# A change to a kernel

A Trainium2 kernel in raw Bass. Each change is traced through the code before it is run; then its result is given, and at the end why.

## The inputs

From the reference program:

~~~python
kernel_name = 'mk_flamingo_gated_d2_seqx_r4_2f54d1'
~~~

The reference program's inputs, by name, type and shape:

~~~text
x: float32 [8, 256, 512]
ctx_2048: float32 [8, 256, 512]
mask_Bx1xSxS_fk0: float32 [8, 1, 256, 256]
g_xattn: float32 [2]
g_ffn: float32 [2]
L0_ffn_gate_w: float32 [64, 512]
L0_ffn_w_gate: float32 [64, 352, 512]
L0_ffn_w_up: float32 [64, 352, 512]
L0_ffn_w_down: float32 [64, 512, 352]
L0_ffn_sh_gate: float32 [704, 512]
L0_ffn_sh_up: float32 [704, 512]
L0_ffn_sh_down: float32 [512, 704]
L1_xattn_Wq: float32 [512, 512]
L1_xattn_Wk: float32 [512, 512]
L1_xattn_Wv: float32 [512, 512]
L1_xattn_Wo: float32 [512, 512]
L1_xattn_gate: float32 [1, 32, 1, 1]
L1_ffn_router_weight: float32 [8, 512]
L1_ffn_router_bias: float32 [8]
L1_ffn_gate_up_proj: float32 [8, 512, 1024]
L1_ffn_gate_up_proj_bias: float32 [8, 1024]
L1_ffn_down_proj: float32 [8, 512, 512]
L1_ffn_down_proj_bias: float32 [8, 512]
~~~

## The kernel

This version passes the check below. Parts that the changes do not touch are left out, as marked.

~~~python
import concourse.bass as bass
from concourse import mybir
from contextlib import ExitStack
F32 = mybir.dt.float32
U32 = mybir.dt.uint32
F32R = mybir.dt.float32r
ALU = mybir.AluOpType
ACT = mybir.ActivationFunctionType
AX = mybir.AxisListType
ds = bass.ds
P = 128
B, S, D = 8, 256, 512
T = B * S
TT = T // P
ST = S // P
DC = D // P
EPS = 1e-5
E0, K0, F0 = 64, 6, 352
CAP = 2 * ((T * K0 + E0 - 1) // E0)
CT = CAP // P
SLOTS = E0 * CAP
ZROWS = 4
# ... lines 23 to 27 left out
NTOK = 512
NH, HD = 32, 16
E1, I1, K1 = 8, 512, 2
JT = 3
JC = JT * P
NJ = 2 * (((T * K1 - E1) // JC + E1 + 1) // 2)
FJ = (T * K1 // JC) - 1
MJ = (T + JC - 1) // JC
LIMIT, ALPHA = 7.0, 1.702
# ... lines 37 to 40 left out
        self.eng, self.sem, self.base, self.steps, self.n = eng, sem, base, steps, 0
# ... lines 42 to 52 left out
class Phase:
    def __init__(self, nc, ctx, prefix):
        self.nc, self.ctx, self.prefix, self.held = nc, ctx, prefix, []
        ctx.callback(self.clear)
    def sb(self, name, shape, dt=F32):
        return self.ctx.enter_context(self.nc.sbuf_tensor(self.prefix + name, shape, dt))
    def ps(self, name, shape):
        return self.ctx.enter_context(self.nc.psum_tensor(self.prefix + name, shape, F32))
    def sem(self, name):
        sem = self.nc.alloc_semaphore(name=self.prefix + name)
        self.held.append(sem)
        return sem
    def sems(self, names):
        return [self.sem(n) for n in names.split()]
    def clear(self):
        if not self.held:
            return
        self.nc.clear_and_free_semaphores(self.held)
        self.nc.all_engine_barrier()
def row(x, i):
    return x[:, ds(i, 1), :].rearrange("p o d -> p (o d)")
# ... lines 74 to 86 left out
        ph = Phase(nc, ctx, "i_")
        raw = ph.sb("raw", [P, 4])
        const_in, = ph.sems("const_in")
        block = ctx.enter_context(nc.Block())
        @block.sync
        def _(sp):
            sp.dma_start(t.ident[:, :], d["ident"]).then_inc(const_in, 16)
            sp.dma_start(t.before[:, :], d["before"]).then_inc(const_in, 16)
            sp.dma_start(raw[:, :], d["gates"]).then_inc(const_in, 16)
            sp.dma_start(t.x[:, :, :], d["x"].rearrange("b (t p) d -> p (b t) d", p=P)).then_inc(const_in, 16)
            sp.wait_ge(const_in, 64)
        @block.vector
        def _(dve):
            dve.memset(t.ones[:, :], 1.0)
            dve.memset(t.minus_half[:, :], -0.5)
        @block.scalar
        def _(act):
            act.wait_ge(const_in, 64)
            act.activation(t.gates[:, :], raw[:, :], ACT.Tanh)
def zero_slots(eng, t, d, n):
    slots = d["slots"].rearrange("(n p r) d -> n p (r d)", p=P, r=ZROWS)
# ... lines 108 to 111 left out
        ph = Phase(nc, ctx, "a_")
# ... lines 113 to 125 left out
        stats_ready, rstd_ready, q_ready, score_ready, bias_ready, prob_ready = ph.sems(
            "stats_ready rstd_ready q_ready score_ready bias_ready prob_ready")
        ctx_scaled, out_ready, x_added, batch_done, dve_step, pool_step, zero_ready = ph.sems(
            "ctx_scaled out_ready x_added batch_done dve_step pool_step zero_ready")
        block = ctx.enter_context(nc.Block())
        @block.sync
        def _(sp):
            with sp.Fori(0, B // 2) as j:
                for p in range(2):
                    b = 2 * j + p
                    sp.wait_ge(batch_done, b + 1)
                    sp.dma_start(cn[p][:, :, :], d["ctx"][ds(b, 1), :, :].rearrange("o (t p) d -> p (o t) d", p=P)).then_inc(ctx_in[p], 16)
                    sp.dma_start(ct[p][:, :, :], d["ctx_t"][ds(b, 1), :, :].rearrange("o (c p) s -> p (o c) s", p=P)).then_inc(ctx_in[p], 16)
        @block.gpsimd
        def _(pool):
            pool.sem_inc(batch_done, 2)
            pool.memset(t.zero[:, :], 0.0).then_inc(zero_ready, 1)
            pool.wait_ge(stats_ready, 1)
            row_rstd(pool, Serial(pool, pool_step, 0, 2), t)
            pool.sem_inc(rstd_ready, 1)
# ... lines 146 to 176 left out
        def _(act):
            act.wait_ge(zero_ready, 1)
            with act.Fori(0, B // 2) as j:
                for p in range(2):
                    b = 2 * j + p
                    act.wait_ge(ctx_in[p], 32 * (j + 1))
                    for k in range(ZA // B):
                        zero_slots(act, t, d, ZA // B * b + k)
                    act.wait_ge(batch_done, b + 1)
                    for e in range(DC):
                        act.wait_ge(bias_ready, DC * b + e + 1)
                        act.activation(prob[p][:, e, :], score[e][:, :], ACT.Exp, bias=nb[p][:, e:e + 1], scale=scale,
                                       accum_out=ssum[p][:, e:e + 1]).then_inc(prob_ready, 1)
# ... lines 190 to 208 left out
def transposed_tile(pe, psum, src, t):
    for c in range(DC):
        mm = pe.transpose(psum[:, c * P:(c + 1) * P], src[:, c * P:(c + 1) * P], t.ident[:, :])
    return mm
# ... lines 213 to 230 left out
def route_and_share(nc, t, d):
    W = E0 + 2
    NF = len(FTS)
    NS = NTOK // P
    with ExitStack() as ctx:
        ph = Phase(nc, ctx, "r_")
        t.xn = ph.sb("xn", [P, TT, D])
# ... lines 238 to 241 left out
        xns = [ph.sb(f"xns{p}", [P, D]) for p in range(2)]
        xts = [ph.sb(f"xts{p}", [P, D]) for p in range(2)]
        logit = ph.sb("logit", [P, TT, E0])
# ... lines 245 to 253 left out
        addr_f = ph.sb("addr_f", [P, TT, 8])
        rows = xns
        to = [ph.sb(f"to{p}", [P, 8], U32) for p in range(2)]
# ... lines 257 to 261 left out
        pg = [ph.ps(f"pg{p}", [P, NTOK]) for p in range(2)]
        pu = [ph.ps(f"pu{p}", [P, NTOK]) for p in range(2)]
        po = [ph.ps(f"po{p}", [P, D]) for p in range(2)]
        count = ph.ps("count", [P, TT, E0])
        tp, lg = pg, pu
        load = count[:, 0, :]
        router_in, weights_in, stats_ready, rstd_ready, xn_ready, xn_copied, tp_ready, xts_ready, xt_ready, logit_ready, logit_out = ph.sems(
            "router_in weights_in stats_ready rstd_ready xn_ready xn_copied tp_ready xts_ready xt_ready logit_ready logit_out")
        exp_asked, exp_ready, chosen_ready, counted, placed, loads_ready, routed, dve_step, pool_step = ph.sems(
            "exp_asked exp_ready chosen_ready counted placed loads_ready routed dve_step pool_step")
        addr_ready, staged, tiles_staged, gate_done, up_done, silu_ready, h_ready, out_done, x_added = ph.sems(
            "addr_ready staged tiles_staged gate_done up_done silu_ready h_ready out_done x_added")
        scattered = [ph.sem(f"scattered{p}") for p in range(2)]
        block = ctx.enter_context(nc.Block())
        def over(x):
            return x[:, :].unsqueeze(2).to_broadcast([P, TT, E0])
        @block.sync
        def _(sp):
            sp.dma_start(gate_wt[:, :, :], d["gate_wt"].rearrange("(c p) e -> p c e", p=P)).then_inc(router_in, 16)
            sp.dma_start(slot_base[:, :], d["slot_base"]).then_inc(router_in, 16)
            sp.dma_start(wg[:, :, :], d["sh_gate"].rearrange("(c p) f -> p c f", p=P)).then_inc(weights_in, 16)
            sp.dma_start(wu[:, :, :], d["sh_up"].rearrange("(c p) f -> p c f", p=P)).then_inc(weights_in, 16)
            for k, (f, n) in enumerate(FTS):
                sp.dma_start(wd[0:n, k, :], d["sh_down"][f:f + n, :]).then_inc(weights_in, 16)
            with sp.Fori(ZA, ZN) as n:
                zero_slots(sp, t, d, n)
# ... lines 288 to 312 left out
            def copy_tile(i, p):
                act.wait_ge(tp_ready, 2 + i + 1)
                act.wait_ge(xt_ready, i + 1)
                act.wait_ge(logit_ready, i + 1)
                act.activation(xts[p][:, :], tp[p][:, :], ACT.Copy).then_inc(xts_ready, 1)
            def copy_logits(i, p):
                act.wait_ge(logit_ready, 2 + i + 1)
                act.activation(row(logit, i), lg[p][:, 0:E0], ACT.Copy).then_inc(logit_out, 1)
# ... lines 321 to 429 left out
            def turn(i, p, first=False):
                pe.wait_ge(xn_ready, i + 1)
                if not first:
                    pe.wait_ge(xts_ready, i - 1)
                transposed_tile(pe, tp[p], xns[p], t).then_inc(tp_ready, 1)
            def logits(i, p, first=False):
                pe.wait_ge(xts_ready, i + 1)
                if not first:
                    pe.wait_ge(logit_out, i - 1)
                for c in range(DC):
                    mm = pe.matmul(lg[p][:, 0:E0], xts[p][:, c * P:(c + 1) * P], gate_wt[:, c, :], start=(c == 0), stop=(c == DC - 1))
                mm.then_inc(logit_ready, 1)
# ... lines 442 to 485 left out
def experts(nc, t, d):
    with ExitStack() as ctx:
        ph = Phase(nc, ctx, "e_")
        NF = len(FT0)
# ... lines 490 to 497 left out
        tp = [ph.ps(f"tp{p}", [P, D]) for p in range(2)]
        pg = [ph.ps(f"pg{p}", [P, D]) for p in range(2)]
        pu = [ph.ps(f"pu{p}", [P, D]) for p in range(2)]
        po = [ph.ps(f"po{p}", [P, D]) for p in range(2)]
        weights_in = [ph.sem(f"weights_in{p}") for p in range(2)]
        xs_in = [ph.sem(f"xs_in{p}") for p in range(2)]
        stored = [ph.sem(f"stored{p}") for p in range(2)]
        tp_ready, xt_ready, gate_done, up_done, silu_ready, h_ready, out_done, eo_ready = ph.sems(
            "tp_ready xt_ready gate_done up_done silu_ready h_ready out_done eo_ready")
        block = ctx.enter_context(nc.Block())
# ... lines 508 to 516 left out
        def _(sp):
            with sp.Fori(0, E0 // 2) as j:
                for p in range(2):
                    e = 2 * j + p
                    sp.wait_ge(out_done, CT * (e + 1))
                    sp.dma_start(wg[p][:, :, :], d["w_gate"][ds(e, 1), :, :, :].rearrange("o p c f -> (o p) c f")).then_inc(weights_in[p], 16)
                    sp.dma_start(wu[p][:, :, :], d["w_up"][ds(e, 1), :, :, :].rearrange("o p c f -> (o p) c f")).then_inc(weights_in[p], 16)
                    for k, (f, m) in enumerate(FT0):
                        sp.dma_start(wd[p][0:m, k, :], d["w_down"][ds(e, 1), f:f + m, :].rearrange("o f d -> (o f) d")).then_inc(weights_in[p], 16)
        @block.gpsimd
        def _(pool):
            pool.sem_inc(tp_ready, 2 * CT)
            with pool.Fori(0, E0 // 2) as j:
                for p in range(2):
                    e = 2 * j + p
                    def body(n):
                        pool.wait_ge(tp_ready, CT * (e + 1))
                        pool.dma_start(xs[p][:, 0:n, :], d["slots"][ds(e * CAP, n * P), :].rearrange("(s p) d -> p s d", p=P)).then_inc(xs_in[p], 16)
                    by_load(pool, e, body)
# ... lines 536 to 597 left out
        def _(pe):
# ... lines 599 to 607 left out
            def up(j, e, p):
                def body(n):
                    pe.wait_ge(weights_in[p], 16 * (2 + NF) * (j + 1))
                    pe.wait_ge(xt_ready, 2 + CT * (e + 1))
                    for k, (f, m) in enumerate(FT0):
# ... lines 613 to 618 left out
                        for c in range(DC):
                            mm = pe.matmul(pu[q][0:m, 0:n * P], wu[p][:, c, f:f + m], xt[p][:, c, 0:n * P], start=(c == 0), stop=(c == DC - 1))
                        mm.then_inc(up_done, 1)
                by_load(pe, e, body)
            def down(e, p):
                def body(n):
                    pe.wait_ge(h_ready, 2 + NF * (e + 1))
                    for s in range(n):
                        pe.wait_ge(eo_ready, CT * e + s + 1)
                        for k, (f, m) in enumerate(FT0):
                            mm = pe.matmul(po[(CT * p + s) % 2][:, :], h[p][0:m, k, s * P:(s + 1) * P], wd[p][0:m, k, :], start=(k == 0), stop=(k == NF - 1))
                        mm.then_inc(out_done, rest(n, s))
# ... lines 631 to 644 left out
def combine(nc, t, d, prefix, choices):
    with ExitStack() as ctx:
        ph = Phase(nc, ctx, prefix)
        addr_f = ph.sb("addr_f", [P, TT, 8])
        low = ph.sb("low", [P, TT, 8])
        frm = [ph.sb(f"frm{p}", [P, 8], U32) for p in range(2)]
        y = [ph.sb(f"y{p}", [P, choices, D]) for p in range(2)]
        addr_ready, staged, tiles_staged, y_used = ph.sems("addr_ready staged tiles_staged y_used")
        gathered = [ph.sem(f"gathered{p}") for p in range(2)]
        block = ctx.enter_context(nc.Block())
        @block.gpsimd
        def _(pool):
            pool.tensor_scalar(low[:, :, :], t.addr[:, :, :], 1.0, None, ALU.max).then_inc(addr_ready, 1)
            pool.wait_ge(addr_ready, 1)
            pool.tensor_scalar(addr_f[:, :, :], low[:, :, :], -1.0, None, ALU.add).then_inc(addr_ready, 1)
            pool.wait_ge(addr_ready, 2)
            with pool.Fori(0, TT // 2) as j:
                for p in range(2):
                    i = 2 * j + p
                    pool.wait_ge(y_used, choices * (i + 1))
                    pool.tensor_copy(frm[p][:, :], row(addr_f, i)).then_inc(staged, 1)
                    pool.wait_ge(staged, i + 1)
                    pool.sem_inc(tiles_staged, 1)
                    for k in range(choices):
                        pool.indirect_dma_start(out=y[p][:, k, :], out_offset=None, in_=d["slots"],
                                                in_offset=bass.IndirectOffsetOnAxis(ap=frm[p][:, k:k + 1], axis=0),
                                                bounds_check=SLOTS - 1, oob_is_err=False).then_inc(gathered[p], 16)
        @block.vector
        def _(dve):
            dve.sem_inc(y_used, 2 * choices)
            with dve.Fori(0, TT // 2) as j:
                for p in range(2):
                    i = 2 * j + p
                    dve.wait_ge(gathered[p], 16 * choices * (j + 1))
                    for k in range(choices):
                        xs = row(t.x, i)
# ... lines 681 to 687 stand in the diff
        t.weight = ph.sb("weight", [P, TT, K0])
        t.load = ph.sb("load", [P, E0], U32)
        with ExitStack() as inner:
            ph = Phase(nc, inner, "z_")
            t.zero = ph.sb("zero", [P, ZROWS * D])
            t.zeroed, = ph.sems("zeroed")
            layer0_attention(nc, t, d)
            route_and_share(nc, t, d)
        experts(nc, t, d)
        combine(nc, t, d, "c_", K0)
def layer1_attention(nc, t, d):
    NU = ST * NH // 2
    NM = NH // 8
    NG = NH // 4
    NP = 4
    LT = 3
    NR = 3 * NM * 4 // 2
    KT = 2 * ST
    SWAP = [i ^ (HD // 2) for i in range(32)]
    with ExitStack() as ctx:
        ph = Phase(nc, ctx, "q_")
# ... lines 709 to 722 left out
        xns = masked[:, :, :, :].rearrange("p a k s -> p a (k s)")
        top = ph.sb("top", [P, 4])
        ntop = [ph.sb(f"ntop{p}", [P, 4]) for p in range(2)]
        total = [ph.sb(f"total{p}", [P, 4]) for p in range(2)]
# ... lines 727 to 743 left out
        weights_in, ctx_in, mask_in, gates_ready, stats_ready, rstd_ready, xn_ready, xtp_ready, xt_ready = ph.sems(
            "weights_in ctx_in mask_in gates_ready stats_ready rstd_ready xn_ready xtp_ready xt_ready")
        q_done, k_done, ak_done, v_done, av_done, q_turned, k_turned, q_split, k_split, ak_high, ak_split, v_ready = ph.sems(
            "q_done k_done ak_done v_done av_done q_turned k_turned q_split k_split ak_high ak_split v_ready")
        rep_in, rep_ready, stack_done, stacked_act, stacked_dve = ph.sems("rep_in rep_ready stack_done stacked_act stacked_dve")
        score_ready, mask_used, top_ready, exp_ready, norm_ready, prob_ready, tps_ready, probt0_ready, probt1_ready, value_done = ph.sems(
            "score_ready mask_used top_ready exp_ready norm_ready prob_ready tps_ready probt0_ready probt1_ready value_done")
        ot_copied, out_ready, dve_step, pool_step, norm_seen, dve_seen = ph.sems("ot_copied out_ready dve_step pool_step norm_seen dve_seen")
        block = ctx.enter_context(nc.Block())
# ... lines 753 to 779 left out
        def _(pool):
            pool.wait_ge(stats_ready, 1)
            row_rstd(pool, Serial(pool, pool_step, 0, 2), t)
            pool.sem_inc(rstd_ready, 1)
            with pool.Fori(0, B) as b:
                for u in range(NU):
                    pool.wait_ge(norm_ready, b * NU + u + 1)
                    pool.sem_inc(norm_seen, 1)
                    for k in range(4):
                        half = prob[u % NP][:, k % 2, (k // 2) * S:(k // 2 + 1) * S]
                        pool.tensor_scalar(half, half, norm[u % 2][:, k:k + 1], 1.0, ALU.mult, ALU.mult).then_inc(prob_ready, 1)
# ... lines 791 to 919 left out
        def _(pe):
# ... lines 921 to 931 left out
            with pe.Fori(0, B) as b:
# ... lines 933 to 938 left out
                def stack(kind):
                    for c in range(8 * kind, 8 * kind + 8):
                        if c >= 4:
                            pe.wait_ge((stacked_act, stacked_dve)[c % 2], NR // 2 * b + c // 2 - 1)
                        _, m, a, _ = stack_tiles(c)
# ... lines 944 to 961 left out
                for i in range(NU + LT + 1):
                    if i < NU:
                        g, s, pr, pair = unit(i)
                        if i >= 2:
                            pe.wait_ge(exp_ready, 4 * (b * NU + i - 1))
                        for k in range(2):
                            mm = pe.matmul(score[i % 2][:, k, :], qs[64 * k:64 * k + 64, pair, s * P:(s + 1) * P], ks[64 * k:64 * k + 64, pair, :], start=True, stop=True)
                        mm.then_inc(score_ready, 1)
                    v = i - LT
                    if 0 <= v < NU:
# ... lines 972 to 975 left out
                        for k in range(2):
                            mm = transposed_tile(pe, tps[:, k, :], prob[v % NP][:, k, :], t)
                        mm.then_inc(tps_ready, 1)
                    v = i - LT - 1
                    if v >= 0 and v % 4 == 3:
# ... lines 981 to 985 left out
                        for n in range(KT):
                            for c in range(4):
                                mm = pe.matmul(ot[g % 2][32 * c:32 * c + HD, 0:S], vv[:, n, 4 * g + c, :], probt[g % 2][:, c, n, :], start=(n == 0), stop=(n == KT - 1))
                        mm.then_inc(value_done, 1)
                pe.wait_ge(ot_copied, NG * (b + 1))
                for s in range(ST):
                    for g in range(NG):
                        mm = pe.matmul(tps[:, s, :], ots[:, g, s * P:(s + 1) * P], wo[:, g, :], start=(g == 0), stop=(g == NG - 1))
                    mm.then_inc(out_ready, 1)
def moe1(nc, t, d):
    with ExitStack() as ctx:
# ... lines 997 to 1002 stand in the diff
            ph = Phase(nc, inner, "u_")
# ... lines 1004 to 1010 stand in the diff
        ph = Phase(nc, ctx, "w_")
# ... lines 1012 to 1018 stand in the diff
        xns = [ph.sb(f"xns{p}", [P, D]) for p in range(2)]
        xts = [ph.sb(f"xts{p}", [P, D]) for p in range(2)]
        logit = ph.sb("logit", [P, TT, W])
# ... lines 1022 to 1028 stand in the diff
        total = ph.sb("total", [P, TT])
        started = ph.sb("started", [P, E1, MJ])
        jobs_of = ph.sb("jobs_of", [P, E1])
        jobs_up_to = ph.sb("jobs_up_to", [P, E1, E1])
        job_end = ph.sb("job_end", [P, E1])
# ... lines 1034 to 1050 stand in the diff
        @block.sync
# ... lines 1052 to 1058 stand in the diff
        @block.gpsimd
        def _(pool):
            pool.sem_inc(xn_copied, 2)
            pool.wait_ge(stats_ready, 1)
            row_rstd(pool, Serial(pool, pool_step, 0, 2), t)
            pool.sem_inc(rstd_ready, 1)
            with pool.Fori(0, TT // 2) as j:
                for p in range(2):
                    i = 2 * j + p
                    pool.wait_ge(xn_ready, i + 1)
# ... lines 1069 to 1086 stand in the diff
            dve.sem_inc(stats_ready, 1)
            dve.wait_ge(rstd_ready, 1)
            with dve.Fori(0, TT // 2) as j:
                for p in range(2):
                    i = 2 * j + p
# ... lines 1092 to 1099 stand in the diff
            for i in range(TT):
                step(dve.max(top[:, i, :], logit[:, i, :]))
            dve.tensor_tensor(expd[:, :, :], logit[:, :, 0:E1], over(top[:, :, 0]), ALU.subtract).then_inc(exp_asked, 1)
            step(dve.memset(top[:, :, K1:8], FMIN))
# ... lines 1104 to 1107 left out
            for i in range(1, TT + 1):
                ins = dve.tensor_tensor(chosen_before[:, i, :], chosen_before[:, i - 1, :], chosen[:, i - 1, :], ALU.add)
                if i == TT:
                    ins.then_inc(chosen_ready, 1)
                else:
                    step(ins)
            dve.wait_ge(exp_ready, 1)
# ... lines 1115 to 1121 stand in the diff
            step(dve.reduce_sum(jobs_of[:, :], started[:, :, :], axis=AX.X))
            step(dve.tensor_tensor(jobs_up_to[:, :, :], jobs_of[:, :].unsqueeze(1).to_broadcast([P, E1, E1]), up_to[:, :, :], ALU.mult))
            step(dve.reduce_sum(job_end[:, :], jobs_up_to[:, :, :], axis=AX.X))
            step(dve.tensor_tensor(slot_base[:, :], job_end[:, :], jobs_of[:, :], ALU.subtract))
            step(dve.tensor_scalar(slot_base[:, :], slot_base[:, :], float(JC), 1.0, ALU.mult, ALU.add))
# ... lines 1127 to 1131 left out
            step(dve.tensor_tensor(job_counts[:, :], job_end[:, E1 - 1:E1].to_broadcast([P, NJ]), job_number[:, :], ALU.is_gt))
            step(dve.reduce_sum(total[:, 0:2], job_counts[:, :].rearrange("p (j two) -> p two j", two=2), axis=AX.X))
            step(dve.tensor_copy(t.jobs[:, 1:3], total[:, 0:2]))
            step(dve.tensor_tensor(place[:, :, :], count, slot_base[:, :].unsqueeze(1).to_broadcast([P, TT, E1]), ALU.add))
            step(dve.tensor_tensor(place[:, :, :], place[:, :, :], chosen[:, :, :], ALU.mult))
# ... lines 1137 to 1143 stand in the diff
                step(dve.tensor_tensor(taken[:, :, 0:E1], place[:, :, :], slot, ALU.is_equal))
# ... lines 1145 to 1191 stand in the diff
        xs = [ph.sb(f"xs{p}", [P, JT, D]) for p in range(2)]
        xt = [ph.sb(f"xt{p}", [P, DC, JC]) for p in range(2)]
        gate = [ph.sb(f"gate{p}", [P, JC]) for p in range(2)]
        sig = [ph.sb(f"sig{p}", [P, JC]) for p in range(2)]
        up0 = [ph.sb(f"up0{p}", [P, JC]) for p in range(2)]
        up1 = [ph.sb(f"up1{p}", [P, JC]) for p in range(2)]
        h = [ph.sb(f"h{p}", [P, NF, JC]) for p in range(2)]
        eo = [ph.sb(f"eo{p}", [P, JT, D]) for p in range(2)]
        tp = [ph.ps(f"tp{p}", [P, D]) for p in range(2)]
# ... lines 1201 to 1214 stand in the diff
        def expert_of(eng, job):
            return eng.value_load(t.job_expert[0:1, ds(job, 1)], min_val=0, max_val=E1 - 1)
        def slots_of(job):
# ... lines 1218 to 1230 stand in the diff
            with sp.Fori(1, NJ // 2) as j:
                for p in range(2):
                    job = 2 * j + p
                    with sp.If(n > job):
                        e = expert_of(sp, job)
                        sp.wait_ge(tp_ready, JT * (job - 1))
                        sp.dma_start(xs[p][:, :, :], slots_of(job)).then_inc(xs_in[p], 16)
                        sp.wait_ge(out_done, JT * (job - 1))
                        load_weights(e, p)
        @block.gpsimd
# ... lines 1241 to 1263 stand in the diff
                    act.activation(xt[p][:, :, s * P:(s + 1) * P], tp[(JT * p + s) % 2][:, :].rearrange("p (c s) -> p c s", c=DC),
                                   ACT.Copy).then_inc(xt_ready, 1)
            act.sem_inc(glu_ready, 2)
            copy_rows(0, 0)
            with act.Fori(0, NJ // 2) as j:
                for p in range(2):
                    job = 2 * j + p
                    with act.If(n > job):
                        for k in range(NF):
                            u = NF * job + k
                            act.wait_ge(gate_ready, u + 1)
                            act.wait_ge(glu_ready, u + 1)
                            act.activation(sig[k % 2][:, :], gate[k % 2][:, :], ACT.Sigmoid, scale=ALPHA).then_inc(sig_ready, 1)
                    with act.If(n > job + 1):
                        copy_rows(job + 1, 1 - p)
                    with act.If(n > job):
                        act.wait_ge(eo_ready, 2 + JT * (job + 1))
                        act.dma_start(slots_of(job), eo[p][:, :, :]).then_inc(stored[p], 16)
            mine = [act.value_load(t.jobs[0:1, 1 + p:2 + p], min_val=FJ // 2, max_val=NJ // 2) for p in range(2)]
            for p in range(2):
                act.wait_ge(stored[p], 16 * mine[p])
                act.sem_inc(all_stored, 1)
# ... lines 1286 to 1300 stand in the diff
                    dve.tensor_tensor(gate[k % 2][:, :], gate[k % 2][:, :], sig[k % 2][:, :], ALU.mult).then_inc(glu_ready, 1)
# ... lines 1302 to 1312 stand in the diff
                for s in range(JT):
                    dve.wait_ge(out_done, JT * job + s + 1)
                    dve.tensor_copy(eo[p][:, s, :], po[(JT * p + s) % 2][:, :]).then_inc(eo_ready, 1)
# ... lines 1316 to 1322 left out
        def _(pe):
            pe.sem_inc(xt_ready, 2)
            n = job_count(pe)
            def transposes(j, job, p):
                pe.wait_ge(xs_in[p], 16 * (j + 1))
                for s in range(JT):
                    pe.wait_ge(xt_ready, JT * job + s + 1)
                    transposed_tile(pe, tp[(JT * p + s) % 2], xs[p][:, s, :], t).then_inc(tp_ready, 1)
            def up(j, job, p):
# ... lines 1332 to 1349 stand in the diff
                    job = 2 * j + p
                    with pe.If(n > job):
                        up(j, job, p)
                    with pe.If(n > job + 1):
# ... lines 1354 to 1369 stand in the diff
        t = Shared()
        t.x = ph.sb("x", [P, TT, D])
        t.mv = ph.sb("mv", [P, TT, 2])
# ... lines 1373 to 1375 left out
        t.gates = ph.sb("gates", [P, 4])
        t.ident = ph.sb("ident", [P, P])
        t.before = ph.sb("before", [P, P])
        t.ones = ph.sb("ones", [P, P])
# ... lines 1380 to 1392 stand in the diff
    from concourse.bass_utils import run_bass_kernel_spmd as _run
    a = {k: np.ascontiguousarray(v) for k, v in inputs.items()}
    def chunked(w):
# ... lines 1396 to 1415 left out
    arrays = {
# ... lines 1417 to 1440 left out
        "job_number": np.broadcast_to(np.arange(NJ, dtype=np.float32), (128, NJ)).copy(),
        "before": np.triu(np.ones((128, 128), np.float32), 1),
    }
# ... lines 1444 to 1449 stand in the diff
~~~

## The check

Each version is built for the chip and then run in the instruction-level simulator with its race detector on. The run must end, and the outputs must be finite and agree with the reference within bounds. A version can fail by a data race, a semaphore race, a deadlock, NaN or inf, wrong values, a read of memory that it has not written, or a refusal by the build. The simulator fills memory that was never written with NaN and refuses most reads of bytes that still belong to an earlier tile.

## Change 1, to the kernel above

~~~diff
--- before.py
+++ after.py
@@ -681,7 +681,7 @@
                         w = t.weight[:, ds(i, 1), k:k + 1].rearrange("p o k -> p (o k)")
                         dve.scalar_tensor_tensor(out=xs, in0=y[p][:, k, :], scalar=w, in1=xs, op0=ALU.mult, op1=ALU.add).then_inc(y_used, 1)
                         dve.wait_ge(y_used, 2 * choices + choices * i + k + 1)
-def layer0(nc, t, d, stop):
+def layer0(nc, t, d):
     with ExitStack() as ctx:
         ph = Phase(nc, ctx, "m_")
         t.addr = ph.sb("addr", [P, TT, 8])
@@ -997,6 +997,7 @@
         ph = Phase(nc, ctx, "v_")
         t.addr = ph.sb("addr", [P, TT, 8])
         t.weight = ph.sb("weight", [P, TT, K1])
+        t.mix = ph.sb("mix", [P, TT, E1])
         t.job_expert = ph.sb("job_expert", [P, NJ], U32)
         t.jobs = ph.sb("jobs", [P, 4], U32)
         with ExitStack() as inner:
@@ -1004,7 +1005,7 @@
             t.xn = ph.sb("xn", [P, TT, D])
             route1(nc, t, d)
             experts1(nc, t, d)
-        combine(nc, t, d, "y_", K1)
+        combine_and_store(nc, t, d)
 def route1(nc, t, d):
     W = E1 + 8 - K1
     with ExitStack() as ctx:
@@ -1012,7 +1013,6 @@
         stats6 = ph.sb("stats6", [P, TT, 6])
         router_t = ph.sb("router_t", [P, DC, E1])
         router_b = ph.sb("router_b", [P, E1])
-        down_b = ph.sb("down_b", [E1, D])
         job_starts = ph.sb("job_starts", [P, E1, MJ])
         up_to = ph.sb("up_to", [P, E1, E1])
         job_number = ph.sb("job_number", [P, NJ])
@@ -1022,7 +1022,6 @@
         taken = ph.sb("taken", [P, TT, W])
         top = ph.sb("top", [P, TT, 8])
         expd = ph.sb("expd", [P, TT, E1])
-        mix = ph.sb("mix", [P, TT, E1])
         chosen = ph.sb("chosen", [P, TT, E1])
         chosen_before = ph.sb("chosen_before", [P, TT + 1, E1])
         place = ph.sb("place", [P, TT, E1])
@@ -1034,17 +1033,15 @@
         slot_base = ph.sb("slot_base", [P, E1])
         ended = ph.sb("ended", [P, NJ, E1])
         job_counts = ph.sb("job_counts", [P, NJ])
-        mixt = ph.sb("mixt", [E1, T])
         tp = [ph.ps(f"tp{p}", [P, D]) for p in range(2)]
-        lg = ph.ps("lg", [P, D])
-        mt = ph.ps("mt", [E1, T])
-        out = ph.ps("out", [P, D])
-        count = lg[:, 0:TT * E1].rearrange("p (i e) -> p i e", e=E1)
-        load = lg[:, TT * E1:(TT + 1) * E1]
+        lg = [ph.ps(f"lg{p}", [P, D]) for p in range(2)]
+        counts = ph.ps("counts", [P, D])
+        count = counts[:, 0:TT * E1].rearrange("p (i e) -> p i e", e=E1)
+        load = counts[:, TT * E1:(TT + 1) * E1]
         weights_in, stats_ready, rstd_ready, xn_ready, xn_copied, tp_ready, xts_ready, logit_ready, logit_out = ph.sems(
             "weights_in stats_ready rstd_ready xn_ready xn_copied tp_ready xts_ready logit_ready logit_out")
-        exp_asked, exp_ready, mix_ready, mt_ready, mixt_ready, bias_ready, x_added, chosen_ready, counted, dve_step, pool_step = ph.sems(
-            "exp_asked exp_ready mix_ready mt_ready mixt_ready bias_ready x_added chosen_ready counted dve_step pool_step")
+        exp_asked, exp_ready, mix_ready, chosen_ready, counted, dve_step, pool_step = ph.sems(
+            "exp_asked exp_ready mix_ready chosen_ready counted dve_step pool_step")
         block = ctx.enter_context(nc.Block())
         def over(x, n=E1):
             return x.unsqueeze(2).to_broadcast([P, TT, n])
@@ -1052,7 +1049,6 @@
         def _(sp):
             sp.dma_start(router_t[:, :, :], d["router_t"].rearrange("(c p) e -> p c e", p=P)).then_inc(weights_in, 16)
             sp.dma_start(router_b[:, :], d["router_b"]).then_inc(weights_in, 16)
-            sp.dma_start(down_b[:, :], d["down_b"]).then_inc(weights_in, 16)
             sp.dma_start(job_starts[:, :, :], d["job_starts"]).then_inc(weights_in, 16)
             sp.dma_start(up_to[:, :, :], d["up_to"]).then_inc(weights_in, 16)
             sp.dma_start(job_number[:, :], d["job_number"]).then_inc(weights_in, 16)
@@ -1069,18 +1065,23 @@
                     pool.tensor_copy(row(t.xn, i), xns[p][:, :]).then_inc(xn_copied, 1)
         @block.scalar
         def _(act):
-            with act.Fori(0, TT // 2) as j:
-                for p in range(2):
-                    i = 2 * j + p
-                    act.wait_ge(tp_ready, 2 + i + 1)
-                    act.wait_ge(logit_ready, i + 1)
-                    act.activation(xts[p][:, :], tp[p][:, :], ACT.Copy).then_inc(xts_ready, 1)
-                    act.wait_ge(logit_ready, 2 + i + 1)
-                    act.activation(logit[:, ds(i, 1), 0:E1].rearrange("p o e -> p (o e)"), lg[:, 0:E1], ACT.Copy).then_inc(logit_out, 1)
+            def copy_tile(i, p):
+                act.wait_ge(tp_ready, 2 + i + 1)
+                act.wait_ge(logit_ready, i + 1)
+                act.activation(xts[p][:, :], tp[p][:, :], ACT.Copy).then_inc(xts_ready, 1)
+            def copy_logits(i, p):
+                act.wait_ge(logit_ready, 2 + i + 1)
+                act.activation(logit[:, ds(i, 1), 0:E1].rearrange("p o e -> p (o e)"), lg[p][:, 0:E1], ACT.Copy).then_inc(logit_out, 1)
+            copy_tile(0, 0)
+            with act.Fori(0, TT // 2 - 1) as j:
+                for p in range(2):
+                    copy_tile(2 * j + p + 1, 1 - p)
+                    copy_logits(2 * j + p, p)
+            copy_tile(TT - 1, 1)
+            copy_logits(TT - 2, 0)
+            copy_logits(TT - 1, 1)
             act.wait_ge(exp_asked, 1)
             act.activation(expd[:, :, :], expd[:, :, :], ACT.Exp).then_inc(exp_ready, 1)
-            act.wait_ge(mt_ready, 1)
-            act.activation(mixt[:, :], mt[:, :], ACT.Copy).then_inc(mixt_ready, 1)
         @block.vector
         def _(dve):
             row_stats(dve, Serial(dve, dve_step, 0, ROW_STATS), t, stats6)
@@ -1092,8 +1093,8 @@
                     dve.wait_ge(tp_ready, i + 1)
                     dve.wait_ge(xn_copied, i + 1)
                     dve.tensor_scalar(xns[p][:, :], row(t.x, i), t.mv_at(i, 0), t.rstd_at(i), ALU.subtract, ALU.mult).then_inc(xn_ready, 1)
-            dve.wait_ge(logit_out, 1 + TT)
-            dve.wait_ge(weights_in, 6 * 16)
+            dve.wait_ge(logit_out, TT)
+            dve.wait_ge(weights_in, 5 * 16)
             step = Serial(dve, dve_step, ROW_STATS, 4 + 2 * TT + TT + 3 + 16 + TT + 3 * K1)
             step(dve.tensor_tensor(logit[:, :, 0:E1], logit[:, :, 0:E1], router_b[:, :].unsqueeze(1).to_broadcast([P, TT, E1]), ALU.add))
             step(dve.memset(logit[:, :, E1:W], FMIN))
@@ -1115,7 +1116,7 @@
             step(dve.tensor_tensor(expd[:, :, :], expd[:, :, :], chosen[:, :, :], ALU.mult))
             step(dve.reduce_sum(total[:, :], expd[:, :, :], axis=AX.X))
             step(dve.reciprocal(total[:, :], total[:, :]))
-            dve.tensor_tensor(mix[:, :, :], expd[:, :, :], over(total[:, :]), ALU.mult).then_inc(mix_ready, 1)
+            dve.tensor_tensor(t.mix[:, :, :], expd[:, :, :], over(total[:, :]), ALU.mult).then_inc(mix_ready, 1)
             dve.wait_ge(counted, 1)
             step(dve.tensor_copy(slot_base[:, :], load))
             step(dve.tensor_tensor(started[:, :, :], slot_base[:, :].unsqueeze(2).to_broadcast([P, E1, MJ]), job_starts[:, :, :], ALU.is_gt))
@@ -1137,7 +1138,7 @@
             for i in range(TT):
                 step(dve.max(t.addr[:, i, :], place[:, i, :]))
             dve.wait_ge(mix_ready, 1)
-            dve.tensor_scalar(expd[:, :, :], mix[:, :, :], t.gates[:, 3:4], None, ALU.mult).then_inc(mix_ready, 1)
+            dve.tensor_scalar(expd[:, :, :], t.mix[:, :, :], t.gates[:, 3:4], None, ALU.mult).then_inc(mix_ready, 1)
             dve.wait_ge(mix_ready, 2)
             for k in range(K1):
                 slot = over(t.addr[:, :, k])
@@ -1145,47 +1146,46 @@
                 step(dve.tensor_tensor(taken[:, :, 0:E1], taken[:, :, 0:E1], expd[:, :, :], ALU.mult))
                 step(dve.reduce_sum(t.weight[:, :, k], taken[:, :, 0:E1], axis=AX.X))
             step.close()
-            for i in range(TT):
-                dve.wait_ge(bias_ready, i + 1)
-                dve.scalar_tensor_tensor(out=t.x[:, i, :], in0=out[:, :], scalar=t.gates[:, 3:4], in1=t.x[:, i, :],
-                                         op0=ALU.mult, op1=ALU.add).then_inc(x_added, 1)
         @block.tensor
         def _(pe):
             pe.sem_inc(tp_ready, 2)
             pe.sem_inc(logit_ready, 2)
-            pe.sem_inc(logit_out, 1)
-            pe.wait_ge(weights_in, 6 * 16)
-            with pe.Fori(0, TT // 2) as j:
-                for p in range(2):
-                    i = 2 * j + p
-                    pe.wait_ge(xn_ready, i + 1)
-                    transposed_tile(pe, tp[p], xns[p], t).then_inc(tp_ready, 1)
-                    pe.wait_ge(xts_ready, i + 1)
-                    pe.wait_ge(logit_out, i + 1)
-                    for c in range(DC):
-                        mm = pe.matmul(lg[:, 0:E1], xts[p][:, c * P:(c + 1) * P], router_t[:, c, :], start=(c == 0), stop=(c == DC - 1))
-                    mm.then_inc(logit_ready, 1)
-            pe.wait_ge(logit_out, 1 + TT)
+            def turn(i, p, first=False):
+                pe.wait_ge(xn_ready, i + 1)
+                if not first:
+                    pe.wait_ge(xts_ready, i - 1)
+                transposed_tile(pe, tp[p], xns[p], t).then_inc(tp_ready, 1)
+            def logits(i, p, first=False):
+                pe.wait_ge(xts_ready, i + 1)
+                if not first:
+                    pe.wait_ge(logit_out, i - 1)
+                for c in range(DC):
+                    mm = pe.matmul(lg[p][:, 0:E1], xts[p][:, c * P:(c + 1) * P], router_t[:, c, :], start=(c == 0), stop=(c == DC - 1))
+                mm.then_inc(logit_ready, 1)
+            pe.wait_ge(weights_in, 5 * 16)
+            turn(0, 0, first=True)
+            for i in range(2):
+                turn(i + 1, 1 - i, first=(i == 0))
+                logits(i, i, first=True)
+            with pe.Fori(1, TT // 2 - 1) as j:
+                for p in range(2):
+                    turn(2 * j + p + 1, 1 - p)
+                    logits(2 * j + p, p)
+            turn(TT - 1, 1)
+            logits(TT - 2, 0)
+            logits(TT - 1, 1)
             pe.wait_ge(chosen_ready, 1)
             pe.matmul(count, t.before[:, :], chosen[:, :, :], start=True, stop=False)
             pe.matmul(count, t.ones[:, :], chosen_before[:, 0:TT, :], start=False, stop=True)
             pe.matmul(load, t.ones[:, :], chosen_before[:, TT, :], start=True, stop=True).then_inc(counted, 1)
-            pe.wait_ge(mix_ready, 1)
-            for i in range(TT):
-                mm = pe.transpose(mt[:, i * P:(i + 1) * P], mix[:, i, :], t.ident[:, :])
-            mm.then_inc(mt_ready, 1)
-            pe.wait_ge(mixt_ready, 1)
-            for i in range(TT):
-                if i:
-                    pe.wait_ge(x_added, i)
-                pe.matmul(out[:, :], mixt[:, i * P:(i + 1) * P], down_b[:, :], start=True, stop=True).then_inc(bias_ready, 1)
 def experts1(nc, t, d):
     NF = I1 // P
     with ExitStack() as ctx:
         ph = Phase(nc, ctx, "x_")
         addr_f = ph.sb("addr_f", [P, TT, 8])
-        rows = [ph.sb(f"rows{p}", [P, D]) for p in range(2)]
-        to = [ph.sb(f"to{p}", [P, 8], U32) for p in range(2)]
+        to = ph.sb("to", [P, TT, 8], U32)
+        down_b = ph.sb("down_b", [E1, D])
+        mixt = ph.sb("mixt", [E1, T])
         wgu = [ph.sb(f"wgu{p}", [P, DC, 2, I1]) for p in range(2)]
         wd = [ph.sb(f"wd{p}", [P, NF, D]) for p in range(2)]
         bgu = ph.sb("bgu", [P, E1, 2 * NF])
@@ -1201,14 +1201,14 @@
         pg = [ph.ps(f"pg{p}", [P, D]) for p in range(2)]
         pu = [ph.ps(f"pu{p}", [P, D]) for p in range(2)]
         po = [ph.ps(f"po{p}", [P, D]) for p in range(2)]
+        mt = [tp[0], tp[1], pg[0], pg[1]]
         weights_in = [ph.sem(f"weights_in{p}") for p in range(2)]
-        scattered = [ph.sem(f"scattered{p}") for p in range(2)]
         xs_in = [ph.sem(f"xs_in{p}") for p in range(2)]
         stored = [ph.sem(f"stored{p}") for p in range(2)]
-        addr_ready, staged, tiles_staged, all_scattered, all_stored, bias_in, tp_ready, xt_ready, gate_done, up_done = ph.sems(
-            "addr_ready staged tiles_staged all_scattered all_stored bias_in tp_ready xt_ready gate_done up_done")
-        gate_ready, up0_ready, sig_ready, up1_ready, glu_ready, h_ready, out_done, eo_ready, up_seen = ph.sems(
-            "gate_ready up0_ready sig_ready up1_ready glu_ready h_ready out_done eo_ready up_seen")
+        addr_ready, scattered, down_b_in, mt_ready, mixt_ready, bias_ready, x_added, all_stored, bias_in, tp_ready, xt_ready, gate_done, up_done = ph.sems(
+            "addr_ready scattered down_b_in mt_ready mixt_ready bias_ready x_added all_stored bias_in tp_ready xt_ready gate_done up_done")
+        gate_ready, up0_ready, sig_ready, up1_ready, glu_ready, h_ready, out_done, eo_ready = ph.sems(
+            "gate_ready up0_ready sig_ready up1_ready glu_ready h_ready out_done eo_ready")
         block = ctx.enter_context(nc.Block())
         def job_count(eng):
             return eng.value_load(t.jobs[0:1, 0:1], min_val=FJ, max_val=NJ)
@@ -1218,13 +1218,14 @@
             return d["slots"][ds(job * JC, JC), :].rearrange("(s p) d -> p s d", p=P)
         @block.sync
         def _(sp):
+            sp.dma_start(down_b[:, :], d["down_b"]).then_inc(down_b_in, 16)
             sp.dma_start(bgu[:, :, :], d["gate_up_b"]).then_inc(bias_in, 16)
             def load_weights(e, p):
                 sp.dma_start(wgu[p][:, :, :, :], d["gate_up"][ds(e, 1), :, :, :, :].rearrange("o p c g f -> (o p) c g f")).then_inc(weights_in[p], 16)
                 sp.dma_start(wd[p][:, :, :], d["down"][ds(e, 1), :, :].rearrange("o (k p) d -> p (o k) d", p=P)).then_inc(weights_in[p], 16)
             for p in range(2):
                 load_weights(expert_of(sp, p), p)
-            sp.wait_ge(all_scattered, 1)
+            sp.wait_ge(scattered, 16 * K1 * TT)
             for p in range(2):
                 sp.dma_start(xs[p][:, :, :], slots_of(p)).then_inc(xs_in[p], 16)
             n = job_count(sp)
@@ -1241,23 +1242,19 @@
         def _(pool):
             pool.tensor_scalar(addr_f[:, :, :], t.addr[:, :, :], -1.0, None, ALU.add).then_inc(addr_ready, 1)
             pool.wait_ge(addr_ready, 1)
-            scatter_rows(pool, t, d, K1, addr_f, rows, to, staged, tiles_staged, scattered)
-            pool.sem_inc(all_scattered, 1)
-            n = job_count(pool)
-            pool.sem_inc(h_ready, 2)
-            with pool.Fori(0, NJ // 2) as j:
-                for p in range(2):
-                    job = 2 * j + p
-                    with pool.If(n > job):
-                        for k in range(NF):
-                            u = NF * job + k
-                            pool.wait_ge(up0_ready, u + 1)
-                            pool.wait_ge(h_ready, u + 1)
-                            pool.sem_inc(up_seen, 1)
-                            pool.tensor_scalar(up1[k % 2][:, :], up0[k % 2][:, :], -LIMIT, 1.0, ALU.max, ALU.add).then_inc(up1_ready, 1)
+            pool.tensor_copy(to[:, :, :], addr_f[:, :, :]).then_inc(addr_ready, 1)
+            pool.wait_ge(addr_ready, 2)
+            pool.sem_inc(addr_ready, 1)
+            for i in range(TT):
+                for k in range(K1):
+                    pool.indirect_dma_start(out=d["slots"], out_offset=bass.IndirectOffsetOnAxis(ap=to[:, i, k:k + 1], axis=0),
+                                            in_=t.xn[:, i, :], in_offset=None, bounds_check=SLOTS - 1, oob_is_err=False).then_inc(scattered, 16)
         @block.scalar
         def _(act):
             n = job_count(act)
+            for k in range(DC):
+                act.wait_ge(mt_ready, k + 1)
+                act.activation(mixt[:, k * D:(k + 1) * D], mt[k][0:E1, :], ACT.Copy).then_inc(mixt_ready, 1)
             def copy_rows(job, p):
                 for s in range(JT):
                     act.wait_ge(tp_ready, JT * job + s + 1)
@@ -1286,15 +1283,28 @@
         @block.vector
         def _(dve):
             dve.sem_inc(eo_ready, 2)
+            dve.sem_inc(up0_ready, 2)
+            n = job_count(dve)
+            with dve.Fori(0, TT // 2) as j:
+                for p in range(2):
+                    i = 2 * j + p
+                    dve.wait_ge(bias_ready, i + 1)
+                    dve.scalar_tensor_tensor(out=row(t.x, i), in0=po[p][:, :], scalar=t.gates[:, 3:4], in1=row(t.x, i),
+                                             op0=ALU.mult, op1=ALU.add).then_inc(x_added, 1)
             dve.wait_ge(bias_in, 16)
-            n = job_count(dve)
             def one_job(job, j, p):
                 e = expert_of(dve, job)
-                def clamp(k):
-                    for psum, dst, half, done, ready in ((pg, gate, 0, gate_done, gate_ready), (pu, up0, 1, up_done, up0_ready)):
-                        bias = bgu[:, ds(e, 1), half * NF + k:half * NF + k + 1].rearrange("p o k -> p (o k)")
-                        dve.wait_ge(done, NF * job + k + 1)
-                        dve.tensor_scalar(dst[k % 2][:, :], psum[k % 2][:, 0:JC], bias, LIMIT, ALU.add, ALU.min).then_inc(ready, 1)
+                def clamp_gate(k):
+                    dve.wait_ge(gate_done, NF * job + k + 1)
+                    dve.tensor_scalar(gate[k % 2][:, :], pg[k % 2][:, 0:JC], bgu[:, ds(e, 1), k:k + 1].rearrange("p o k -> p (o k)"),
+                                      LIMIT, ALU.add, ALU.min).then_inc(gate_ready, 1)
+                def clamp_up(k):
+                    u = NF * job + k
+                    dve.wait_ge(up_done, u + 1)
+                    dve.tensor_scalar(up0[k % 2][:, :], pu[k % 2][:, 0:JC], bgu[:, ds(e, 1), NF + k:NF + k + 1].rearrange("p o k -> p (o k)"),
+                                      LIMIT, ALU.add, ALU.min).then_inc(up0_ready, 1)
+                    dve.wait_ge(up0_ready, 2 + u + 1)
+                    dve.tensor_scalar(up1[k % 2][:, :], up0[k % 2][:, :], -LIMIT, 1.0, ALU.max, ALU.add).then_inc(up1_ready, 1)
                 def glu(k):
                     u = NF * job + k
                     dve.wait_ge(sig_ready, u + 1)
@@ -1302,11 +1312,12 @@
                     dve.wait_ge(glu_ready, 2 + u + 1)
                     dve.wait_ge(up1_ready, u + 1)
                     dve.tensor_tensor(h[p][:, k, :], gate[k % 2][:, :], up1[k % 2][:, :], ALU.mult).then_inc(h_ready, 1)
-                    dve.wait_ge(h_ready, 2 + u + 1)
+                    dve.wait_ge(h_ready, u + 1)
                 for k in range(NF):
-                    clamp(k)
+                    clamp_gate(k)
                     if k:
                         glu(k - 1)
+                    clamp_up(k)
                 glu(NF - 1)
                 if j is not None:
                     dve.wait_ge(stored[p], 16 * j)
@@ -1332,18 +1343,30 @@
                 pe.wait_ge(weights_in[p], 32 * (j + 1))
                 pe.wait_ge(xt_ready, 2 + JT * (job + 1))
                 for k in range(NF):
-                    pe.wait_ge(h_ready, NF * job + k + 1)
+                    pe.wait_ge(up0_ready, NF * job + k + 1)
                     for half, psum, done in ((0, pg, gate_done), (1, pu, up_done)):
                         for c in range(DC):
                             mm = pe.matmul(psum[k % 2][:, 0:JC], wgu[p][:, c, half, k * P:(k + 1) * P], xt[p][:, c, :], start=(c == 0), stop=(c == DC - 1))
                         mm.then_inc(done, 1)
             def down(job, p):
-                pe.wait_ge(h_ready, 2 + NF * (job + 1))
+                pe.wait_ge(h_ready, NF * (job + 1))
                 for s in range(JT):
                     pe.wait_ge(eo_ready, JT * job + s + 1)
                     for k in range(NF):
                         mm = pe.matmul(po[(JT * p + s) % 2][:, :], h[p][:, k, s * P:(s + 1) * P], wd[p][:, k, :], start=(k == 0), stop=(k == NF - 1))
                     mm.then_inc(out_done, 1)
+            for k in range(DC):
+                for i in range(DC * k, DC * (k + 1)):
+                    mm = pe.transpose(mt[k][0:E1, (i % DC) * P:(i % DC + 1) * P], t.mix[:, i, :], t.ident[:, :])
+                mm.then_inc(mt_ready, 1)
+            pe.wait_ge(down_b_in, 16)
+            for i in range(TT):
+                if i % DC == 0:
+                    pe.wait_ge(mixt_ready, i // DC + 1)
+                if i >= 2:
+                    pe.wait_ge(x_added, i - 1)
+                pe.matmul(po[i % 2][:, :], mixt[:, i * P:(i + 1) * P], down_b[:, :], start=True, stop=True).then_inc(bias_ready, 1)
+            pe.wait_ge(x_added, TT)
             transposes(0, 0, 0)
             with pe.Fori(0, NJ // 2) as j:
                 for p in range(2):
@@ -1354,16 +1377,45 @@
                         transposes(j + p, job + 1, 1 - p)
                     with pe.If(n > job):
                         down(job, p)
-def store_x(nc, t, d):
+def combine_and_store(nc, t, d):
     with ExitStack() as ctx:
-        ph = Phase(nc, ctx, "o_")
-        stored, = ph.sems("stored")
+        ph = Phase(nc, ctx, "y_")
+        addr_f = ph.sb("addr_f", [P, TT, 8])
+        frm = ph.sb("frm", [P, TT, 8], U32)
+        y = ph.sb("y", [P, TT, K1, D])
+        addr_ready, y_added, tile_done, stored = ph.sems("addr_ready y_added tile_done stored")
+        gathered = [ph.sem(f"gathered{i}") for i in range(TT)]
         block = ctx.enter_context(nc.Block())
+        @block.gpsimd
+        def _(pool):
+            pool.tensor_scalar(addr_f[:, :, :], t.addr[:, :, :], -1.0, None, ALU.add).then_inc(addr_ready, 1)
+            pool.wait_ge(addr_ready, 1)
+            pool.tensor_copy(frm[:, :, :], addr_f[:, :, :]).then_inc(addr_ready, 1)
+            pool.wait_ge(addr_ready, 2)
+            pool.sem_inc(addr_ready, 1)
+            for i in range(TT):
+                for k in range(K1):
+                    pool.indirect_dma_start(out=y[:, i, k, :], out_offset=None, in_=d["slots"],
+                                            in_offset=bass.IndirectOffsetOnAxis(ap=frm[:, i, k:k + 1], axis=0),
+                                            bounds_check=SLOTS - 1, oob_is_err=False).then_inc(gathered[i], 16)
+        @block.vector
+        def _(dve):
+            for i in range(TT):
+                dve.wait_ge(gathered[i], 16 * K1)
+                for k in range(K1):
+                    if k:
+                        dve.wait_ge(y_added, (K1 - 1) * i + k)
+                    ins = dve.scalar_tensor_tensor(out=t.x[:, i, :], in0=y[:, i, k, :], scalar=t.weight[:, i, k:k + 1], in1=t.x[:, i, :],
+                                                   op0=ALU.mult, op1=ALU.add)
+                    ins.then_inc(tile_done if k == K1 - 1 else y_added, 1)
         @block.sync
         def _(sp):
-            sp.dma_start(d["out"].rearrange("b (t p) d -> p (b t) d", p=P), t.x[:, :, :]).then_inc(stored, 16)
-            sp.wait_ge(stored, 16)
-def build(nc, d, stop=9):
+            for i in range(TT):
+                sp.wait_ge(tile_done, i + 1)
+                b, s = i // ST, i % ST
+                sp.dma_start(d["out"][b, s * P:(s + 1) * P, :], t.x[:, i, :]).then_inc(stored, 16)
+            sp.wait_ge(stored, 16 * TT)
+def build(nc, d):
     d["slots"] = nc.dram_tensor("expert_slots", (SLOTS, D), F32, kind="Internal").ap()
     with ExitStack() as ctx:
         ph = Phase(nc, ctx, "g_")
@@ -1380,13 +1432,9 @@
         t.mv_at = lambda i, k: t.mv[:, ds(i, 1), k:k + 1].rearrange("p o d -> p (o d)")
         t.rstd_at = lambda i: t.rstd[:, ds(i, 1)]
         load_constants(nc, t, d)
-        layer0(nc, t, d, stop)
-        if stop >= 3:
-            layer1_attention(nc, t, d)
-        if stop >= 4:
-            moe1(nc, t, d)
-        store_x(nc, t, d)
-_STOP = 4
+        layer0(nc, t, d)
+        layer1_attention(nc, t, d)
+        moe1(nc, t, d)
 def kernel(**inputs):
     import numpy as np
     import concourse.bacc as _bacc
@@ -1444,6 +1492,6 @@
     nc = _bacc.Bacc("TRN2", target_bir_lowering=False, num_devices=1)
     d = {n: nc.dram_tensor("in_" + n, v.shape, mybir.dt.from_np(v.dtype), kind="ExternalInput").ap() for n, v in arrays.items()}
     d["out"] = nc.dram_tensor("out_0", a["x"].shape, F32, kind="ExternalOutput").ap()
-    build(nc, d, _STOP)
+    build(nc, d)
     r = _run(nc, [{"in_" + n: v for n, v in arrays.items()}], core_ids=[0])
     return r.results[0]["out_0"]
~~~

### Trace

1. The hunks in order.
 - `layer0` and `build` lose `stop`; `store_x` and `_STOP` go.
 - `moe1`: `t.mix` [128,16,8] now lives in phase `v_`; `combine_and_store` replaces `combine`.
 - `route1`: `down_b`, `mix`, `mixt`, `mt`, `out` go. `lg` becomes two banks and `counts` one bank. The loop is pipelined into `turn`/`logits` and `copy_tile`/`copy_logits`. The bias work leaves.
 - `experts1`: `to` holds all tiles. `down_b`, `mixt`, and `mt` over `tp[0], tp[1], pg[0], pg[1]` arrive. One `scattered` semaphore. The pool `up1` work moves to vector. `h_ready` loses its initial 2, and `up0_ready` gains one.
 - `combine_and_store`: `y` [128,16,2,512], 16 `gathered` semaphores, per-tile stores.

2. Constants: T=2048, TT=16, DC=4, NF=4, JT=3, K1=2. The name lists unpack correctly: 7 names for 7 in `route1`, 13 for 13 and 8 for 8 in `experts1`, 4 for 4 in the last phase. The printed body of `layer0` does not use `stop`.

3. `route1` loads: `router_t`, `router_b`, `job_starts`, `up_to`, `job_number` make 5 DMAs. Both `pe.wait_ge(weights_in, 5 * 16)` and the vector wait match 80.

4. `route1` pipeline. PE order is turn 0; turn 1, logits 0; turn 2, logits 1; for j=1..6 turn 3, logits 2 up to turn 14, logits 13; then turn 15, logits 14, logits 15. ACT order is tile 0; tile 1, logits 0; up to tile 14, logits 13; tile 15, logits 14, logits 15.
 - Turn 2 needs `xts_ready` >= 1, so `tp[0]` has been copied.
 - Logits 2 needs `logit_out` >= 1, so `lg[0]` is free. ACT tile 2 needs `tp_ready` >= 5 and `logit_ready` >= 3, which is 2 plus logits 0, so `xts[0]` is free.
 - Middle, i=8: turn 8 needs `xts_ready` 7; logits 8 needs `xts_ready` 9 and `logit_out` 7.
 - Last: logits 15 needs `logit_out` 14. ACT reaches that after `copy_logits(13)`, which needs only logits 13.
 Is there a cycle? ACT tile i+1 waits for turn i+1 and logits i-1, both ahead of logits i on PE. None exists. `xns[p]` is protected by the vector waits `tp_ready, i + 1` and `xn_copied, i + 1`, each with 2 given at the start.

5. Was the removed PE wait `logit_out, 1 + TT` needed before `count`? It protected `lg`, which shared its bank with the counts. `counts` is now its own bank, and `chosen_ready` orders the operands. Columns 0..127 and 128..135 fit in 512. The `load` matmul clears the written bits of the bank only after the `count` group has ended, so data stay. Vector waits `logit_out, TT`, and the initial extra one has gone with `pe.sem_inc(logit_out, 1)`. The `step` calls are not altered in number.

6. `t.mix` is written in `route1`, whose block ends before `experts1`. `mix_ready` reaches 1, then 2, both waited by vector alone. First new reader: the PE transposes in `experts1`. For k=0..3 they take tiles 4k..4k+3, each [128,8] to [8,128], at columns 0,128,256,384 of one bank. ACT copies `mt[k][0:E1, :]` to `mixt[:, k * D:(k + 1) * D]`, 512 columns, after `mt_ready` k+1. Coverage is 2048 columns.

7. Bias matmul i: `mixt_ready` i//4+1 and `down_b_in` 16 cover both operands, contraction over 8 partitions. i=0,1 write `po[0]`, `po[1]`; i=2 waits `x_added` 1; i=15 waits 14, so tile 13 has been read from `po[1]`. Vector reads `po[p]` after `bias_ready` i+1. Then `pe.wait_ge(x_added, TT)` precedes `transposes`. By then `mixt_ready` was waited to 4, so `tp` and `pg` have been read by ACT before they are rewritten. Each in0 is PSUM and in1 SBUF, one PSUM tensor per vector instruction.

8. Scatter: `to` is written, `addr_ready` 2 is waited, then 32 indirect DMAs each add 16. The total is 512 and `sp.wait_ge(scattered, 16 * K1 * TT)` asks for exactly 512, so the sum over shared increments cannot be met early. `t.xn` is written in the earlier block and stays allocated in `u_`. Are the rows unique? `place` is count plus a base of at least 1, times `chosen`, so the two picked columns per token are at least 1. Columns 2..7 give -1, but only k=0,1 are used. The Trainium skill warns about repeated indices within one DMA; each slot belongs to one token and expert. Descriptor capacity with 32 in flight: the skill names the Pool carve-out as a limit, but gives no count that these 128-row copies break.

9. Job loop, up path. PE: `pe.wait_ge(up0_ready, NF * job + k + 1)`, with 2 given. u=0 and u=1 pass at once. u=2 needs 3, which is `clamp_up(0)`; u=5 needs 6, which is `clamp_up(3)`. So `pu[k%2]` is free.
 Is `pg[k%2]` free too? The wait does not name `gate_ready`. `clamp_gate(u-2)` stands ahead of `clamp_up(u-2)` on vector. The Trainium skill gives VectorE as a strict FIFO, with the next op starting once the pipe empties, except that an unheld one may start earlier. That exception concerns the start; the earlier instruction is a read of `pg` of the same 384 columns. The increment fires when the later instruction ends, after it has streamed its own 384 columns. A read still outstanding at that point would need completion out of FIFO order. The reliance is real, but the ordering holds as stated for this engine.

10. Buffers on vector. `up0` write and `up1` read: `dve.wait_ge(up0_ready, 2 + u + 1)` stands between, value 2+u+1 exactly. `up0[k%2]` at u is rewritten after `glu(u-2)` waited `up1_ready` u-1, so its reader is done. `up1[k%2]` is rewritten after `dve.wait_ge(h_ready, u + 1)` in `glu(u-2)`. `gate[k%2]` likewise, with ACT's read covered by `sig_ready`. `h_ready` now starts at 0; vector waits u+1 and PE `down` waits NF*(job+1): 4 for job 0, 8 for job 1. Both match the removed 2.

11. Deadlock in the job loop? Vector order is gate 0, up 0, gate 1, glu 0, up 1, gate 2, glu 1. PE u=2 needs up 0; glu 0 needs ACT sigmoid 0, which needs `gate_ready` 1 and `glu_ready` 1 out of the 2 given by ACT. ACT gives those after the `mixt` copies, which need only PE transposes. PE u=3 needs up 1, which needs glu 0. No cycle. The last job ends with glu 3, then `down`, then the `eo` copies, with `eo_ready` unchanged.

12. Space in `experts1`, KiB per partition: x 32, xn 32, wgu 32, wd 16, xs, xt, h, eo at 12 each, the four 384-wide pairs 12, mixt 8, down_b 2, small ones a few. About 190 against about 208. PSUM stays at eight banks, since `mt` aliases them. The last phase holds x 32 and y 64.

13. `combine_and_store`: each `gathered[i]` receives 2*16=32 and is waited at 32. Tile i: k=0 raises `y_added` to i+1, k=1 waits i+1; tile 15 waits 16. k=1 raises `tile_done` to i+1, and SP then stores rows s*128 of batch i//2, the same map as `(t p)`. `stored` 256 is waited. Dropping `ALU.max` with 1.0 is harmless, since the used addresses are at least 1, so every `y` row is written.

14. Forecast: no fault found. The riskiest new access is the PE rewrite of `pg[k%2]`, closed by `pe.wait_ge(up0_ready, NF * job + k + 1)` together with VectorE's FIFO order. A detector that wanted a named semaphore for `clamp_gate` would report a data race; that, and the 32 indirect DMAs in flight, are the remaining doubts.

Verdict before the run: it passes the check (chance of passing: 85 in 100).

### Result

The version passed the check.

## Why change 1 passed

A near version failed with a semaphore race:

~~~text
SemaphoreRace: DVE (I-8402) waits for semaphore $104 y_gathered0 >= 16, which can be met by Pool (I-8305) (incremented it to 16) and also by Pool (I-8347) (incremented it to 128): on hardware the wait may pass after either.
~~~

From that version to this one:

~~~diff
--- before.py
+++ after.py
@@ -1385,5 +1385,5 @@
         y = ph.sb("y", [P, TT, K1, D])
         addr_ready, y_added, tile_done, stored = ph.sems("addr_ready y_added tile_done stored")
-        gathered = [ph.sem(f"gathered{p}") for p in range(2)]
+        gathered = [ph.sem(f"gathered{i}") for i in range(TT)]
         block = ctx.enter_context(nc.Block())
         @block.gpsimd
@@ -1398,10 +1398,10 @@
                     pool.indirect_dma_start(out=y[:, i, k, :], out_offset=None, in_=d["slots"],
                                             in_offset=bass.IndirectOffsetOnAxis(ap=frm[:, i, k:k + 1], axis=0),
-                                            bounds_check=SLOTS - 1, oob_is_err=False).then_inc(gathered[k], 16)
+                                            bounds_check=SLOTS - 1, oob_is_err=False).then_inc(gathered[i], 16)
         @block.vector
         def _(dve):
             for i in range(TT):
+                dve.wait_ge(gathered[i], 16 * K1)
                 for k in range(K1):
-                    dve.wait_ge(gathered[k], 16 * (i + 1))
                     if k:
                         dve.wait_ge(y_added, (K1 - 1) * i + k)
~~~

The easiest place to break is the gather count in `combine_and_store`. Pool issues all 32 gathers with no wait between them. The near version put them on two semaphores, 16 gathers each, and waited `dve.wait_ge(gathered[k], 16 * (i + 1))`.

The message shows the result: the wait for `y_gathered0` >= 16 can be met by I-8305 (to 16) and by I-8347 (to 128). 128 is the eighth increment of 16 on that semaphore, likely tile 7's k=0 gather, while tile 0's may still be landing. The Trainium skill's DMA page gives the mechanism: a DMA's 16 comes from engines that finish separately, so two DMAs in flight on one semaphore can fill a count early.

Here `then_inc(gathered[i], 16)` gives each semaphore exactly 2 gathers, and `dve.wait_ge(gathered[i], 16 * K1)` asks for 32, the whole sum. No subset can meet it. The rule comes from the message and that page.

The older `combine` could share `gathered[p]` because `pool.wait_ge(y_used, choices * (i + 1))` held tile i+2 until tile i was used. The scatter is safe the same way as the new gather: `sp.wait_ge(scattered, 16 * K1 * TT)` asks for all 512.

The trace in hindsight. Step 13 decides it: `gathered[i]` "receives 2*16=32 and is waited at 32". Step 8 states the principle for `scattered`, 32 times 16 = 512.

Step 14 ranks `pg[k%2]` as the riskiest access and leaves the gathers unnamed.

Step 9 rests partly on inference: the skill gives VectorE a strict FIFO queue. The pass shows that the checker accepts this order and these 32 scatters in flight. It settles neither completion order nor descriptor capacity on a chip; not run there.

To carry over. When a change removes the back-pressure between DMAs and leaves several in flight on one semaphore, check that each wait asks for the full sum of all increments that can be outstanding on it, except those ordered after the wait or after the increments it counts; otherwise a partial count can be met by a later DMA.
